# Transformer stack: cross-attention, gated mixing, routed feed-forward, attention, quantised gated MLP

A Trainium2 kernel in Tile, and a series of changes to it. Each change is traced through the code, then its result is given.

The kernel carries 1,024 tokens through its stages as eight groups of 128 rows held in `x`, each stage opening its own pools. TensorE writes products and transposes into PSUM tiles, ScalarE and VectorE evacuate and normalise them, GpSimd works on SBUF tiles, and DMAs from the sync queue move data. In the mixing stage `make_x`, `make_gate` and `make_bc` prepare operands, and a loop over `g` overlaps `decay` and `mixing` of one group with `gated` and `mixed` of the group before, over three `wide` PSUM slots. In the feed-forward stage `route` stores a block mask in the DRAM tile `kept`, and `load_mask` broadcasts rows of it into three `mkp` slots. Semaphores come from the traced reads and writes of each tile, tiles of one tag share its slots, and `pin` is `tc.keep_in_program_order`.

## The inputs

The reference program's inputs, by name, type and shape:

~~~text
x: float32 [16, 64, 512]
ctx_512: float32 [16, 1601, 256]
L0_xattn_Wq: float32 [512, 512]
L0_xattn_bq: float32 [512]
L0_xattn_Wk: float32 [256, 512]
L0_xattn_bk: float32 [512]
L0_xattn_Wv: float32 [256, 512]
L0_xattn_bv: float32 [512]
L0_xattn_Wo: float32 [512, 512]
L0_xattn_bo: float32 [512]
L0_attn_W_logA: float32 [16, 1, 32]
L0_attn_b_logA: float32 [16, 1]
L0_attn_W_XBC: float32 [16, 160, 32]
L0_attn_b_XBC: float32 [16, 160]
L0_attn_W_gate: float32 [16, 32, 32]
L0_attn_b_gate: float32 [16, 32]
L0_attn_W_out: float32 [512, 512]
L0_attn_b_out: float32 [512]
L0_ffn_router_w: float32 [16, 512]
L0_ffn_router_b: float32 [16]
L0_ffn_w1: float32 [2048, 512]
L0_ffn_b1: float32 [2048]
L0_ffn_w2: float32 [512, 2048]
L0_ffn_b2: float32 [512]
L1_xattn_Wq: float32 [512, 512]
L1_xattn_bq: float32 [512]
L1_xattn_Wk: float32 [256, 512]
L1_xattn_bk: float32 [512]
L1_xattn_Wv: float32 [256, 512]
L1_xattn_bv: float32 [512]
L1_attn_Wq: float32 [512, 64]
L1_attn_Wk: float32 [512, 64]
L1_attn_Wv: float32 [512, 512]
L1_ffn_w_gate: float32 [1536, 512]
L1_ffn_w_up: float32 [1536, 512]
L1_ffn_w_down: float32 [512, 1536]
~~~

## The kernel

This version passes the check below. Parts that the changes do not touch are left out, as marked.

~~~python
import math
from contextlib import ExitStack
import concourse.bass as bass
import concourse.tile as tile
from concourse import mybir
from concourse._compat import with_exitstack
from concourse.masks import make_identity
F32 = mybir.dt.float32
AF = mybir.ActivationFunctionType
ALU = mybir.AluOpType
AX = mybir.AxisListType
PSUM = bass.MemoryType.PSUM
P = 128
B, LQ, D = 16, 64, 512
NT = B * LQ
G = NT // P
LK, CD = 1601, 256
KC = (LK + P - 1) // P
FULL = (KC - 1) * P
KQ = ((0, 401), (401, 400), (801, 400), (1201, 400))
KB = ((0, 512), (512, 512), (1024, 512), (1536, 65))
NBLK, TOPK = 16, 4
FI = 1536
FC = FI // P
LN_EPS = 1e-5
NEG = -1.0e30
NORM0 = {18: (0,), 19: (1,), 20: (2,), 21: (3,), 27: (4,), 28: (5,)}
NPREP = 31
RND = 12582912.0
QMAX = 32767.0
# ... lines 31 to 33 left out
def nkeys(c):
    return min(P, LK - c * P)
@with_exitstack
def perceiver_kernel(ctx: ExitStack, tc: tile.TileContext, x_d, ctxT_d, ctx_d, cols_d, rows_d,
# ... lines 38 to 41 left out
    def pool(stack, name, bufs=1, side="left", **kw):
        return stack.enter_context(
            tc.tile_pool(name=name, bufs=bufs, side=side, reuse_waits="tile", **kw))
    def mm(out, lhsT, rhs, start=True, stop=True):
        pe.matmul(out, lhsT=lhsT, rhs=rhs, start=start, stop=stop)
    turn = [0]
    def evac(out, in_):
        turn[0] += 1
        if turn[0] % 2:
            v.tensor_copy(out, in_)
        else:
            s.copy(out, in_)
    const = pool(ctx, "const")
    small = pool(ctx, "small", bufs=4)
    x = const.tile([P, G, D], F32, name="x", tag="x")
    cols = const.tile([P, NCOL], F32, name="cols", tag="cols")
    nc.sync.dma_start(out=cols, in_=cols_d)
    ident = const.tile([P, P], F32, name="ident", tag="ident")
    make_identity(nc, ident)
    eps = const.tile([P, 1], F32, name="eps", tag="eps")
    gp.memset(eps, LN_EPS)
    def col(at, n=1):
        return cols[:, at:at + n]
# ... lines 65 to 67 left out
    def load_w(name, src):
        n = src.shape[1]
        t = wpool.tile([P, n], F32, name=name, tag="w", padded_shape=[P, 2080])
        nc.sync.dma_start(out=t, in_=src)
        return t
    wkv0 = wpool.tile([P, 2048], F32, name="wkv0", tag="w", padded_shape=[P, 2080])
    nc.sync.dma_start(out=wkv0[:, :1024], in_=wkv0_d[:, :1024])
    rows = rpool.tile([P, NROW], F32, name="rows", tag="rows")
    def row(at, n=D):
        return rows[:, at:at + n]
    xnT = const.tile([P, 4, NT], F32, name="xnT", tag="xnT")
    lnp = pool(ctx, "lnp", bufs=2)
    st = const.tile([P, G, 6], F32, name="st", tag="st")
    mv = const.tile([P, G, 2], F32, name="mv", tag="mv")
    rstd = const.tile([P, G], F32, name="rstd", tag="rstd")
    def free(ins):
        return ins
    def ln_stats(g, pin=free):
        pin(v.bn_stats(st[:, g, :], x[:, g, :]))
        pin(v.bn_aggr(mv[:, g, :], st[:, g, :]))
    def ln_scale(g0, g1, pin=free):
        pin(s.activation(rstd[:, g0:g1], mv[:, g0:g1, 1], AF.Sqrt, bias=eps))
        pin(v.reciprocal(rstd[:, g0:g1], rstd[:, g0:g1]))
    def ln_norm(g, pin=free, xn=None):
        if xn is None:
            xn = lnp.tile([P, D], F32, name="xn", tag="xn")
        pin(v.tensor_scalar(xn, x[:, g, :], mv[:, g, 0:1], rstd[:, g:g + 1],
                            ALU.subtract, ALU.mult))
        return xn
    def ln_transpose(g, xn, ps_pool, pin=free, dst=None, seen=None):
        ps = ps_pool.tile([P, 4, P], F32, name="ps", tag="mm")
        for c in range(4):
            pin(pe.transpose(ps[:, c, :], xn[:, c * P:(c + 1) * P], ident))
        dst = xnT if dst is None else dst
        pin(s.copy(dst[:, :, g * P:(g + 1) * P], ps))
        if seen is not None:
            seen(g, ps)
    def ln_out(g, ps_pool, **kw):
        ln_transpose(g, ln_norm(g), ps_pool, **kw)
    def add_rows(bias, g0=0, g1=G):
        for g in range(g0, g1):
            gp.tensor_tensor(x[:, g, :], x[:, g, :], bias, ALU.add)
    dram = pool(ctx, "dram", space=bass.MemoryType.DRAM)
    grid = [dram.tile([P, 512], F32, name=f"grid{n}", tag=f"grid{n}") for n in range(3 * FC)]
# ... lines 112 to 116 left out
    def piece_load(n, prep):
        w = prep.tile([P, 16, 32], F32, name="w", tag="wraw")
        raw[n] = (w, prep.tile([P, 16], F32, name="wsc", tag="wsc"),
                  prep.tile([P, 16], F32, name="winv", tag="winv"))
        nc.sync.dma_start(out=w, in_=pieces[n].rearrange("p (b i) -> p b i", b=16))
    def piece_scale(n, pin=free):
        w, sc, inv = raw[n]
        pin(v.tensor_reduce(sc, w, AX.X, ALU.max, apply_absolute_value=True))
        pin(v.tensor_scalar(sc, sc, 1.0 / 7.0, 1e-12, ALU.mult, ALU.max))
        pin(v.reciprocal(inv, sc))
        pin(gp.tensor_tensor(w, w, inv.unsqueeze(2).to_broadcast([P, 16, 32]), ALU.mult))
    def piece_round(n, pin=free):
        w = raw[n][0]
        pin(v.tensor_scalar(w, w, RND, RND, ALU.add, ALU.subtract))
    def piece_store(n, pin=free):
        w, sc, inv = raw.pop(n)
        pin(gp.tensor_tensor(w, w, sc.unsqueeze(2).to_broadcast([P, 16, 32]), ALU.mult))
        nc.sync.dma_start(out=grid[n], in_=w.rearrange("p b i -> p (b i)"))
    with ExitStack() as st1:
# ... lines 136 to 139 left out
        def load_ctx(b):
            ctxT[b] = ctxp.tile([P, 2, LK], F32, name="ctxT", tag="ctxT")
            nc.sync.dma_start(out=ctxT[b], in_=ctxT_d[b].rearrange("(c p) k -> p c k", p=P))
        ones = qop.tile([P, P], F32, name="ones", tag="ones")
# ... lines 144 to 147 left out
        pin = tc.keep_in_program_order
        def pmm(out, lhsT, rhs, start=True, stop=True):
            pin(pe.matmul(out, lhsT=lhsT, rhs=rhs, start=start, stop=stop))
        kts, vts, sts, first, rms, nms, accs, avs = {}, {}, {}, {}, {}, {}, {}, {}
        def k_proj(u, i, z):
            b, c = u // 2, 2 * (u % 2) + i
            o, n = KQ[z]
            if z == 0:
                kts[u, i] = ktp.tile([P, LK], F32, name="kt", tag="kt")
            ps = ps_mm.tile([P, 512], F32, name="ps", tag="mm")
# ... lines 158 to 161 left out
        def v_proj(u, k):
            n = nkeys(k)
            b, e = u // 2, 256 * (u % 2)
            t = vts[u, k] = vp.tile([P, 256], F32, name="vt", tag="vt")
            ps = ps_mm.tile([P, 256], F32, name="ps", tag="mm")
            for i in range(2):
                pmm(ps[:n, :], ctxT[b][:, i, k * P:k * P + n], wkv0[:, 1, i, e:e + 256],
                    i == 0, i == 1)
            pin(v.tensor_tensor(t[:n, :], ps[:n, :], row(R_BV0 + e, 256)[:n, :], ALU.add))
        def flat(u):
            return sts[u]
        def by_head(t):
            return t.rearrange("p (r i j q) -> p r j i q", r=2, i=2, j=2)
        def scores(u, g):
            ks = range(4 * g, 4 * g + 4)
            last = KC - 1
            if g == 0:
                sts[u] = stp.tile([P, KC, 512], F32, name="st", tag="st")
            st = sts[u]
            sc = [ps_sc.tile([P, 4, 2 * P], F32, name="sc", tag=f"sc{r}") for r in range(2)]
            def one_chunk(out, k):
                n = nkeys(k)
                for i in range(2):
                    for r in range(2):
                        rows_ = slice(64 * r, 64 * r + 64)
                        pmm(out[r][:n, i * P:(i + 1) * P],
                            kts[u, i][rows_, k * P:k * P + n], qds[u % 2][rows_, i, :])
            for k in ks:
                one_chunk([sc[r][:, k - ks[0], :] for r in range(2)], k)
            if last == ks[-1] + 1:
                tail = [ps_mx.tile([P, 2 * P], F32, name="scl", tag="mx"),
                        ps_mm.tile([P, 2 * P], F32, name="scl", tag="mm")]
                one_chunk(tail, last)
            def keep(r):
                pin(s.copy(st[:, ks[0]:ks[-1] + 1, r * 256:(r + 1) * 256], sc[r]))
# ... lines 197 to 212 left out
        def diagonal(u):
            b, c = u // 2, 2 * (u % 2)
            for j in range(4):
                r = slice(32 * j, 32 * j + 32)
                pin(gp.tensor_copy(qds[u % 2][r, :, (j % 2) * LQ:(j % 2 + 1) * LQ],
                                   qo[r, c:c + 2, b * LQ:(b + 1) * LQ]))
        def first_max(u, r):
            if r == 0:
                rms[u] = mxp.tile([P, 2, 512], F32, name="rm", tag="rm")
            half = slice(r * 256, (r + 1) * 256)
            pin(v.tensor_tensor(rms[u][:, :, half], sts[u][:, 0:2, half], first[u][r][:, 2:4, :],
                                ALU.max))
        def last_max(u):
            k = KC - 1
            m = nkeys(k)
            pin(v.tensor_tensor(rms[u][:m, 0], rms[u][:m, 0], sts[u][:m, k, :], ALU.max))
            pin(v.tensor_tensor(rms[u][:, 0], rms[u][:, 0], rms[u][:, 1], ALU.max))
        def maxima(u):
            ps = ps_mx.tile([P, 4, P], F32, name="mt", tag="mx")
            for j in range(4):
                pin(pe.transpose(ps[:, j, :], rms[u][:, 0, j * P:(j + 1) * P], ident))
            nms[u] = mxp.tile([P, 4], F32, name="nm", tag="nm", bufs=2)
            pin(v.tensor_reduce(nms[u], ps, AX.X, ALU.max, negate=True))
        def shift(u):
            nb = ps_mx.tile([P, 4, P], F32, name="nb", tag="mx")
# ... lines 238 to 246 left out
        def exps(u, k):
# ... lines 248 to 253 left out
            if k == 2:
                accs[u] = mxp.tile([P, 2, 512], F32, name="acc", tag="acc")
# ... lines 256 to 260 left out
        def attend(u, i):
            st = sts[u]
            if i == 0:
                avs[u] = ps_av.tile([P, 2, 2, LQ], F32, name="av", tag="av")
# ... lines 265 to 270 left out
        def attend_chunk(u, k):
            st = sts[u]
            n = nkeys(k)
            if k == 0:
                t = ps_sc.tile([P, 2, 512], F32, name="av", tag="sc0")
                avs[u] = [t[:, 0, 0:LQ], t[:, 1, 0:LQ],
                          ps_sc.tile([P, 2, LQ], F32, name="av", tag="sc1")]
# ... lines 278 to 285 left out
        def sum_up(u, t):
            for j in range(4):
                pmm(avs[u][32 * j:32 * j + 32, 1, :, :], ones[:, 0:32],
                    by_head(t)[:, j // 2, j % 2, :, :])
        def divide(u):
            b, hf = u // 2, u % 2
            rs = mxp.tile([P, 2, LQ], F32, name="rs", tag="rs")
            pin(v.reciprocal(rs, avs[u][:, 1]))
            pin(v.tensor_tensor(qo[:, 2 * hf:2 * hf + 2, b * LQ:(b + 1) * LQ], avs[u][:, 0], rs,
                                ALU.mult))
        def project(g, *between):
            po = ps_mm.tile([P, 512], F32, name="ps", tag="mm")
            for i in range(4):
                pmm(po, qo[:, i, g * P:(g + 1) * P], wo0[:, i, :], i == 0, i == 3)
                if i < len(between):
                    between[i]()
            pin(v.tensor_tensor(x[:, g, :], x[:, g, :], po, ALU.add))
        U = 2 * B
        ctxT[0] = ctxp.tile([P, 2, LK], F32, name="ctxT", tag="ctxT")
# ... lines 305 to 318 left out
        with ExitStack() as stq:
            xtp = pool(stq, "xtp0")
            psq = pool(stq, "psq0", bufs=4, space=PSUM)
            xn0 = xtp.tile([P, 4, NT], F32, name="xn0", tag="xn0")
# ... lines 323 to 327 left out
            for h in range(2):
                for e in range(4):
                    ps = psq.tile([P, 512], F32, name="ps", tag="mm")
# ... lines 331 to 335 left out
        wo0 = wpool.tile([P, 4, D], F32, name="wo0", tag="w", padded_shape=[P, 4, 520])
# ... lines 337 to 346 left out
        qds = [mxp.tile([P, 2, P], F32, name="qd", tag=f"qd{i}") for i in range(2)]
# ... lines 348 to 352 left out
        for u in range(U + 1):
            old, new = u >= 1, u < U
            k_at = iter(range(0, KC, 2))
            def next_exps(n):
                for _ in range(n if old else 0):
                    exps(u - 1, next(k_at))
            def next_k(i, z):
                if old and new:
                    k_proj(u, i, z)
            def next_v(*ks):
                for k in ks:
                    v_proj(u, k)
# ... lines 365 to 368 left out
            if u < G:
                pin(gp.tensor_tensor(x[:, u, :], x[:, u, :], row(R_BO0), ALU.add))
            normed = [(g, ln_norm(g, pin)) for g in NORM0.get(u, ())]
            next_k(0, 0)
            if old and new:
                maxima(u - 1)
            next_k(0, 1)
            if not new:
                project(G - 2, lambda: maxima(u - 1), lambda: shift(u - 1))
                divide(u - 2)
                for k in range(0, KC, 2):
# ... lines 380 to 383 left out
                rs = mxp.tile([P, 2, LQ], F32, name="rs", tag="rs")
                pin(v.reciprocal(rs, avs[u - 1][2]))
                for i in range(2):
                    pin(v.tensor_tensor(qo[:, 2 * hf + i, b * LQ:(b + 1) * LQ], avs[u - 1][i],
                                        rs[:, i], ALU.mult))
                break
            if old:
# ... lines 391 to 394 left out
            for g, xn in normed:
                ln_transpose(g, xn, ps_mm, pin)
            next_k(0, 3)
            for z in range(4):
                next_k(1, z)
                next_exps((1, 1, 0, 2)[z])
            if old and u <= NPREP:
                piece_round(u - 1, pin)
            next_v(0, 1)
# ... lines 404 to 410 left out
            g = (u - 2) // 4
            if u >= 2 and (u - 2) % 4 == 3 and g < G - 2:
                project(g)
                ln_stats(g, pin)
                if g in (3, 5):
                    ln_scale(0 if g == 3 else 4, g + 1, pin)
            scores(u, 1)
            if old:
# ... lines 419 to 423 left out
            if u < NPREP:
                piece_scale(u, pin)
            if old and u <= NPREP:
                piece_store(u - 1, pin)
            scores(u, 2)
# ... lines 429 to 433 left out
            next_v(12)
            if u % 2 and u // 2 + 2 < B:
                load_ctx(u // 2 + 2)
        ln_stats(G - 2)
# ... lines 438 to 444 left out
    w1 = w1p.tile([P, 4, 2048], F32, name="w1", tag="w1")
    nc.sync.dma_start(out=w1, in_=w1_d.rearrange("p (c f) -> p c f", c=4))
    rw = w1p.tile([P, 4, NBLK], F32, name="rw", tag="rw")
    nc.sync.dma_start(out=rw, in_=rw_d.rearrange("p (c f) -> p c f", c=4))
    before = w1p.tile([P, NBLK, NBLK], F32, name="before", tag="before")
# ... lines 450 to 452 left out
    rwz = w1p.tile([P, 4, 32], F32, name="rwz", tag="rwz")
    gp.memset(rwz, 0.0)
    gp.tensor_copy(rwz[:, :, :NBLK], rw)
    four = w1p.tile([P, 32], F32, name="four", tag="four")
    v.tensor_reduce(four, ident.rearrange("p (c i) -> p i c", c=4), AX.X, ALU.add)
    with ExitStack() as st2:
        big = pool(st2, "big2")
        upto = big.tile([P, LQ], F32, name="upto", tag="upto")
        later = big.tile([P, P], F32, name="later", tag="later")
# ... lines 462 to 469 left out
        wXA = big.tile([P, 4, 132], F32, name="wXA", tag="wXA")
        nc.sync.dma_start(out=wXA[:, :, 0:128],
                          in_=wm_d[:, 0:512].rearrange("p (c e) -> p c e", c=4))
        nc.sync.dma_start(out=wXA[:, :, 128:132],
                          in_=wm_d[:, 2048:2064].rearrange("p (c e) -> p c e", c=4))
        wB = wm[:, 512:1024].rearrange("p (c e) -> p c e", c=4)
        wC = wm[:, 1024:1536].rearrange("p (c e) -> p c e", c=4)
        wG = wm[:, 1536:2048].rearrange("p (c e) -> p c e", c=4)
        gT = big.tile([P, 4, NT], F32, name="gT", tag="gT")
        X = big.tile([P, G, D], F32, name="X", tag="X")
        la = big.tile([P, G, 16], F32, name="la", tag="la")
        bcp = pool(st2, "bcp")
        tmp = pool(st2, "tmp2", bufs=2)
        ps2 = pool(st2, "ps2", bufs=2, space=PSUM)
        pw2 = pool(st2, "pw2", bufs=3, space=PSUM)
        def wide(name):
            return pw2.tile([P, 2, 512], F32, name=name, tag="wide")
        def make_x(g, mm=mm, pin=free):
            t = slice(g * P, (g + 1) * P)
            ps = wide("pxa")
            for c in range(4):
                mm(ps[:, c // 2, (c % 2) * 132:(c % 2) * 132 + 132], xnT[:, c, t], wXA[:, c, :])
            pv = ps[:, :, 0:264].rearrange("p h (c e) -> p h c e", c=2)
            xb = tmp.tile([P, D], F32, name="xb", tag="xb")
            v.tensor_tensor(xb.rearrange("p (h c e) -> p h c e", h=2, c=2), pv[:, :, :, 0:128],
                            row(R_BX).rearrange("p (h c e) -> p h c e", h=2, c=2), ALU.add)
            pin(s.activation(X[:, g, :], xb, AF.Silu))
            v.tensor_tensor(la[:, g, :].rearrange("p (h c e) -> p h c e", h=2, c=2),
                            pv[:, :, :, 128:132],
                            row(R_BA, 16).rearrange("p (h c e) -> p h c e", h=2, c=2), ALU.add)
        def make_gate(h):
            t = slice(h * 512, (h + 1) * 512)
            for c in range(4):
                ps = ps2.tile([P, 512], F32, name="ps", tag="mm")
                mm(ps, wG[:, c, :], xnT[:, c, t])
                v.tensor_scalar(gT[:, c, t], ps, col(C_BG + c), None, ALU.add)
        bcs = {}
        def make_bc(h, *between):
            BT = bcp.tile([P, 8, 512], F32, name="BT", tag="BT")
            CT = bcp.tile([P, 8, 512], F32, name="CT", tag="CT")
            bcs[h] = BT, CT
            t = slice(h * 512, (h + 1) * 512)
            for c in range(4):
                for i, (t_, w_, b_) in enumerate(((BT, wB, C_BB), (CT, wC, C_BC))):
                    ps = wide("pbc")
                    for r in range(2):
                        k = slice(64 * r, 64 * r + 64)
                        pmm(ps[:, r, :], w_[k, c, :], xnT[k, c, t])
                    for r in range(2):
                        pair = 2 * c + r
                        pin(s.activation(t_[:, pair, :], ps[:, r, :], AF.Silu,
                                         bias=col(b_ + pair)))
                    if 2 * c + i < len(between):
                        between[2 * c + i]()
        shape = [P, 2, 8, LQ]
        upto4 = upto.unsqueeze(1).unsqueeze(1).to_broadcast(shape)
        def decay(g, mm=mm):
            lah = la[:, g, :].rearrange("p (m r) -> p r m", r=2).unsqueeze(3).to_broadcast(shape)
            rt = tmp.tile(shape, F32, name="rt", tag="rt")
            gp.tensor_tensor(rt, upto4, lah, ALU.mult)
            pd = wide("pd")
            for r in range(2):
                mm(pd[:, r, :], later, rt[:, r].rearrange("p m i -> p (m i)"))
            return pd
        def mixing(g, pd):
            BT, CT = bcs[g // 4]
            pg = wide("pg")
            for m in range(8):
                for r in range(2):
                    k = slice(64 * r, 64 * r + 64)
                    for b in range(2):
                        at = (g % 4) * P + 64 * b
                        mm(pg[64 * b:64 * b + 64, r, m * LQ:(m + 1) * LQ],
                           BT[k, m, at:at + LQ], CT[k, m, at:at + LQ])
            ea = tmp.tile(shape, F32, name="ea", tag="ea")
            s.activation(ea.rearrange("p r m i -> p r (m i)"), pd, AF.Exp)
            mt = tmp.tile(shape, F32, name="mt", tag="mt")
            v.tensor_tensor(mt, pg.rearrange("p r (m i) -> p r m i", m=8), upto4, ALU.mult)
            v.tensor_tensor(mt, mt, ea, ALU.mult)
            return mt
        def gated(g, mt, mm=mm):
            py = wide("py")
            pv = py[:, :, 0:256].rearrange("p b (c i) -> p b c i", c=4)
            for c in range(4):
                for b in range(2):
                    k = slice(64 * b, 64 * b + 64)
                    for j in range(4):
                        head = 4 * c + j
                        mm(pv[32 * j:32 * j + 32, b, c, :], X[k, g, head * 32:head * 32 + 32],
                           mt[k, head % 2, head // 2, :])
            gv = gT[:, :, g * P:(g + 1) * P].rearrange("p c (b i) -> p b c i", b=2)
            v.tensor_tensor(gv, gv, pv, ALU.mult)
        def mixed(g, mm=mm):
            po = ps2.tile([P, 512], F32, name="ps", tag="mm")
            for c in range(4):
                mm(po, gT[:, c, g * P:(g + 1) * P], wout[:, c, :], c == 0, c == 3)
            v.tensor_tensor(x[:, g, :], x[:, g, :], po, ALU.add)
            if g != G - 2:
                ln_stats(g)
        for g in range(4):
            make_x(g)
        make_gate(0)
        xns = [ln_norm(g) for g in (G - 2, G - 1)]
        make_bc(0, lambda: None,
                lambda: ln_transpose(G - 2, xns[0], ps2, pin),
                lambda: ln_transpose(G - 1, xns[1], ps2, pin),
                *(lambda g=g: make_x(g, pmm, pin) for g in range(4, G)))
        add_rows(row(R_BOUT))
        make_gate(1)
        mt, xn = None, None
        for g in range(G):
            if g == 4:
                pds = []
                make_bc(1, lambda: None, lambda: gated(g - 1, mt, pmm), lambda: None,
                        lambda: mixed(g - 1, pmm), lambda: None,
                        lambda: pds.append(decay(g, pmm)))
                pd = pds[0]
            else:
                pd = decay(g)
            if g == 1:
                new = mixing(g, pd)
            if g and g != 4:
                gated(g - 1, mt)
            if g >= 2:
                ln_scale(g - 2, g - 1, pin)
                xn = ln_norm(g - 2)
            mt = new if g == 1 else mixing(g, pd)
            if g and g != 4:
                mixed(g - 1)
            if g >= 2:
                ln_transpose(g - 2, xn, ps2)
        gated(G - 1, mt)
        ln_stats(G - 2)
        mixed(G - 1)
        ln_scale(G - 2, G - 1)
        ln_out(G - 2, ps2)
        ln_scale(G - 1, G)
    cT, cN, ctxt, ctxn = {}, {}, {}, {}
    def load_T(g):
        for b in (2 * g, 2 * g + 1) if g < G else ():
            cT[b] = ctxt[g % 2].tile([P, 2, LK], F32, name="cT", tag="cT")
            pin(nc.sync.dma_start(out=cT[b], in_=ctxT_d[b].rearrange("(c p) k -> p c k", p=P)))
    def load_N(g):
        for b in (2 * g, 2 * g + 1) if g < G else ():
            cN[b] = ctxn[g % 2].tile([P, KC, CD], F32, name="cN", tag="cN")
            pin(nc.sync.dma_start(out=cN[b][:, :KC - 1, :],
                                  in_=ctx_d[b, :FULL].rearrange("(p k) c -> p k c", k=KC - 1)))
            pin(nc.sync.dma_start(out=cN[b][:LK - FULL, KC - 1, :], in_=ctx_d[b, FULL:]))
    with ExitStack() as st3:
        big = pool(st3, "big3")
        w2, hT = [], []
        for i in range(4):
            w2.append(big.tile([P, 4, D], F32, name="w2", tag=f"w2{i}"))
            hT.append(big.tile([P, 4, 512], F32, name="hT", tag=f"hT{i}"))
# ... lines 624 to 627 left out
        bias = const.tile([P, 3], F32, name="bias", tag="bias")
        sums = const.tile([P, G + 1], F32, name="sums", tag="sums")
        wb = row(R_BV0)
        kept = dram.tile([NBLK, NT], F32, name="kept", tag="kept")
        st3a = st3.enter_context(ExitStack())
        mkp = pool(st3a, "mkp", bufs=3)
        masks = {}
        tmp = pool(st3a, "tmp3", bufs=2)
        psr = pool(st3, "psr", bufs=2, space=PSUM)
# ... lines 637 to 639 left out
        lg = tmp.tile([P, G, NBLK], F32, name="lg", tag="lg", bufs=1)
        def route(q, mm=mm, pin=free):
            pr = psr.tile([P, 512], F32, name="pr", tag="pr")
            for c in range(4):
                mm(pr[32 * c:32 * c + 32, :], rwz[:, c, :], xnT[:, c, q * 512:(q + 1) * 512])
            lp = tmp.tile([P, 512], F32, name="lp", tag="xn")
            s.copy(lp, pr)
            yield
            pr = psr.tile([P, 4, NBLK], F32, name="pl", tag="pr")
            for k in range(4):
                mm(pr[:, k, :], lp[:, k * P:(k + 1) * P], four[:, :NBLK])
            v.tensor_tensor(lg[:, 4 * q:4 * q + 4, :], pr,
                            row(R_RB, NBLK).unsqueeze(1).to_broadcast([P, 4, NBLK]), ALU.add)
            l4 = lg[:, 4 * q:4 * q + 4, :]
            shape = [P, 4, NBLK, NBLK]
            li = l4.unsqueeze(3).to_broadcast(shape)
            lj = l4.unsqueeze(2).to_broadcast(shape)
            gt = tmp.tile(shape, F32, name="gt", tag="gt", bufs=1)
            eq = tmp.tile(shape, F32, name="eq", tag="eq", bufs=1)
            v.tensor_tensor(gt, lj, li, ALU.is_gt)
            v.tensor_tensor(eq, lj, li, ALU.is_equal)
            v.tensor_tensor(eq, eq, before.unsqueeze(1).to_broadcast(shape), ALU.mult)
            v.tensor_tensor(gt, gt, eq, ALU.add)
            rank = tmp.tile([P, 4, NBLK], F32, name="rank", tag="rank", bufs=1)
            v.tensor_reduce(rank, gt, AX.X, ALU.add)
            v.tensor_scalar(rank, rank, TOPK - 0.5, None, ALU.is_lt)
            yield
            pr = psr.tile([NBLK, 4, P], F32, name="pt", tag="pr")
            for i in range(4):
                pin(pe.transpose(pr[:, i, :], rank[:, i, :], ident))
            keepT = tmp.tile([NBLK, 512], F32, name="keepT", tag="keepT", bufs=1)
            s.copy(keepT, pr.rearrange("p a b -> p (a b)"))
            nc.sync.dma_start(out=kept[:, q * 512:(q + 1) * 512],
                              in_=keepT)
        def load_mask(n):
            q, i = divmod(n, NBLK)
            if q < 2:
                masks[n] = mkp.tile([P, 2, 512], F32, name="mk", tag="mk")
                nc.sync.dma_start(
                    out=masks[n],
                    in_=kept[i:i + 2, q * 512:(q + 1) * 512].partition_broadcast(P))
        wkT = wkv1[:, 0:1024].rearrange("p (c e) -> p c e", c=4)
        wv1 = wkv1[:, 1024:2048].rearrange("p (c e) -> p c e", c=2)
        W = wq1[:, :, 0:CD]
        def fold_weights():
            wqT = [tmp.tile([P, 2, D], F32, name="wqT", tag=n, bufs=1) for n in ("gt", "eq")]
            def part(e):
                return wqT[e // 2][:, e % 2, :]
            for e in range(4):
                ps = ps3.tile([P, 4, P], F32, name="ps", tag="mm")
                for c in range(4):
                    pe.transpose(ps[:, c, :], wq1[:, c, e * P:(e + 1) * P], ident)
                evac(part(e), ps.rearrange("p c d -> p (c d)"))
            ps = ps3.tile([P, D], F32, name="ps", tag="mm")
# ... lines 694 to 697 left out
            for h in range(2):
                ps = ps3.tile([P, 2, CD], F32, name="ps", tag="mm")
# ... lines 700 to 705 left out
        def bias_part(i):
            if i == 0:
                pbs.append(ps3.tile([P, 3], F32, name="pb", tag="mm"))
            for e in range(4):
                mm(pbs[0][:, i:i + 1],
                   wkT[:, e, i * P:(i + 1) * P] if i < 2
                   else col(C_BK1 + e).to_broadcast([P, P]), col(C_BQ1 + e), e == 0, e == 3)
            if i == 2:
                v.tensor_copy(bias, pbs[0])
        pbs = []
        PT = 6
        first = route(0, pmm, pin)
        next(first)
        def masked(q, i):
            h = hT[i // 4][:, i % 4, :]
            v.tensor_tensor(h, h, masks[16 * q + i - i % 2][:, i % 2, :], ALU.mult)
            if i % 2:
                load_mask(16 * q + i + 5)
        def bias_product(g, pin=free):
            xw = lnp.tile([P, D], F32, name="xw", tag="xn")
            gp.tensor_tensor(xw, x[:, g, :], wb, ALU.mult)
            pin(v.tensor_reduce(sums[:, g:g + 1], xw, AX.X, ALU.add))
        for q in range(2):
            t = slice(q * 512, (q + 1) * 512)
            for i in range(NBLK):
                ps = ps3.tile([P, 512], F32, name="ps", tag="mm")
                for c in range(4):
                    (mm if q or i > PT else pmm)(ps, w1[:, c, i * P:(i + 1) * P], xnT[:, c, t],
                                                 c == 0, c == 3)
                h = hT[i // 4][:, i % 4, :]
                s.activation(h, ps, AF.Relu, bias=col(C_B1 + i))
                if q or i > PT:
                    masked(q, i)
                elif i == PT:
                    next(first, None)
                    for n in range(0, 6, 2):
                        load_mask(n)
                    for k in range(PT + 1):
                        masked(q, k)
                elif i == 1:
                    next(first)
                if q and i % 2 == 0 and 2 <= i < 10:
                    ln_out(i // 2 - 1, ps3)
                if q and i % 2 and 2 <= i < 8:
                    bias_part(i // 2 - 1)
                if not q and i == 1:
                    ln_out(G - 1, ps3)
                    add_rows(row(R_B2))
                if not q and i == PT + 1:
                    for _ in route(1):
                        pass
                if not q and 2 <= i < 2 + len(todo):
                    piece_load(todo[i - 2], prep)
                if not q and 3 <= i < 3 + len(todo):
                    piece_scale(todo[i - 3])
                if not q and 4 <= i < 4 + len(todo):
                    piece_round(todo[i - 4])
                    piece_store(todo[i - 4])
# ... lines 764 to 770 left out
            def down(i, k, po):
                mm(po, hT[i // 4][:, i % 4, k * P:(k + 1) * P], w2[i // 4][:, i % 4, :],
                   i == 0, i == NBLK - 1)
            if q == 0:
                for k in range(4):
                    po = ps3.tile([P, 512], F32, name="ps", tag="mm")
# ... lines 777 to 780 left out
            else:
                pos = [ps3.tile([P, 512], F32, name="ps", tag="mm") for k in range(4)]
# ... lines 783 to 793 left out
    with ExitStack() as st4:
# ... lines 795 to 799 left out
        qtT = qp.tile([P, 2, NT], F32, name="qtT", tag="qtT")
        qbk = qp.tile([P, G], F32, name="qbk", tag="qbk")
        def folded_q(h):
            t = slice(h * 512, (h + 1) * 512)
            for c2 in range(2):
                ps = ps_mm.tile([P, 512], F32, name="ps", tag="mm")
                for c in range(4):
                    pmm(ps, W[:, c, c2 * P:(c2 + 1) * P], xnT[:, c, t], c == 0, c == 3)
                s.activation(qtT[:, c2, t], ps, AF.Identity, bias=bias[:, c2:c2 + 1])
        ep4 = pool(st4, "ep4", bufs=2)
# ... lines 810 to 814 left out
        def q_bk(h):
            t = slice(4 * h, 4 * h + 4)
            v.tensor_scalar(qbk[:, t], mv[:, t, 0], sums[:, G:], None, ALU.mult)
            v.tensor_tensor(qbk[:, t], sums[:, t], qbk[:, t], ALU.subtract)
            v.tensor_tensor(qbk[:, t], qbk[:, t], rstd[:, t], ALU.mult)
            v.tensor_scalar(qbk[:, t], qbk[:, t], bias[:, 2:3], None, ALU.add)
        def scores4(g, turns={}, xns=None):
            sc = ps_sc.tile([P, 4 * 512], F32, name="sc", tag="sc")
            for i, (o, n) in enumerate(KB):
                for c in range(2):
                    for r in range(2):
                        b = 2 * g + r
                        pmm(sc[64 * r:64 * r + 64, o:o + n], qtT[:, c, b * LQ:(b + 1) * LQ],
                            cT[b][:, c, o:o + n], c == 0, c == 1)
                for k in turns.get(i, ()):
                    ln_transpose(k, xns[k - 4], ps_mm, pin)
            top = small.tile([P, 1], F32, name="top", tag="top")
            pin(v.tensor_reduce(top, sc[:, :LK], AX.X, ALU.max))
            sh = small.tile([P, 1], F32, name="sh", tag="sh")
            pin(v.tensor_tensor(top, top, qbk[:, g:g + 1], ALU.add))
            pin(v.tensor_tensor(sh, qbk[:, g:g + 1], top, ALU.subtract))
            es4[g] = ep4.tile([P, LK], F32, name="es", tag="es")
            sm4[g] = small.tile([P, 2], F32, name="sm", tag="sm")
# ... lines 838 to 842 left out
        def transpose4(g):
            at = at4[g] = atp4.tile([P, KC, P], F32, name="at", tag="at")
            for k0 in range(0, KC, 4):
                ks = range(k0, min(k0 + 4, KC))
                ps = ps_mm.tile([P, 4, P], F32, name="ps", tag="mm")
                for k in ks:
                    n = nkeys(k)
                    pin(pe.transpose(ps[:n, k - k0, :], es4[g][:, k * P:k * P + n], ident))
                n = nkeys(ks[-1]) if len(ks) == 1 else P
                s.copy(at[:n, k0:k0 + len(ks), :], ps[:n, :len(ks), :])
        def attend4(g):
            u = ps_av.tile([P, CD], F32, name="u", tag="u")
            for k in range(KC):
                n = nkeys(k)
                for r in range(2):
                    pmm(u[64 * r:64 * r + 64, :], at4[g][:n, k, 64 * r:64 * r + 64],
                        cN[2 * g + r][:n, k, :], k == 0, k == KC - 1)
            rs = small.tile([P, 1], F32, name="rs1", tag="rs1")
            v.tensor_tensor(rs, sm4[g][:, 0:1], sm4[g][:, 1:2], ALU.add)
            v.reciprocal(rs, rs)
            us4[g] = ep4.tile([P, CD], F32, name="us", tag="us", bufs=1)
            v.tensor_scalar(us4[g], u, rs, None, ALU.mult)
        def turn4(g):
            ps = ps_mm.tile([P, 2, P], F32, name="ps", tag="mm")
            for c in range(2):
                pin(pe.transpose(ps[:, c, :], us4[g][:, c * P:(c + 1) * P], ident))
            us4[g] = ep4.tile([P, 2, P], F32, name="uT", tag="uT", bufs=1)
            s.copy(us4[g], ps)
        def output4(g):
            po = ps_mm.tile([P, 512], F32, name="ps", tag="mm")
            for c in range(2):
                pmm(po, us4[g][:, c, :], wv1[:, c, :], c == 0, c == 1)
            v.tensor_tensor(x[:, g, :], x[:, g, :], po, ALU.add)
            ln_stats(g)
# ... lines 877 to 879 left out
        xns = atp4.tile([P, KC, P], F32, name="at", tag="at").rearrange("p k r -> p (k r)")
# ... lines 881 to 912 left out
    mx = const.tile([P, 5, 24], F32, name="mx", tag="mx")
    def absmax(i, k, in_):
        axis = AX.XY if len(in_.shape) == 3 else AX.X
        v.tensor_reduce(mx[:, i, k:k + 1], in_, axis, ALU.max, apply_absolute_value=True)
    wug = pool(ctx, "wug", side="right", bufs=2)
    wst = pool(ctx, "wst", side="right", bufs=4)
    wgT = wug.tile([P, 4, FI], F32, name="wgT", tag="wf")
    wuT = wug.tile([P, 4, FI], F32, name="wuT", tag="wf")
    def transposed_grid(n, dst, ps_pool, evac=evac):
        w = wst.tile([P, 512], F32, name="w", tag="wraw")
        nc.sync.dma_start(out=w, in_=grid[n])
        ps = ps_pool.tile([P, 4, P], F32, name="psw", tag="psw")
        for c in range(4):
            pe.transpose(ps[:, c, :], w[:, c * P:(c + 1) * P], ident)
        evac(dst, ps)
    with ExitStack() as st5:
        big = pool(st5, "big5")
        wqk = big.tile([P, 4, P], F32, name="wqk", tag="wqk")
        nc.sync.dma_start(out=wqk, in_=wqk_d.rearrange("p (c e) -> p c e", c=4))
        wv2 = big.tile([P, 4, D], F32, name="wv2", tag="wv2")
        nc.sync.dma_start(out=wv2, in_=wv2_d.rearrange("p (c e) -> p c e", c=4))
        mask5 = big.tile([P, P], F32, name="mask5", tag="mask5")
# ... lines 935 to 938 left out
        QT = big.tile([64, NT], F32, name="QT", tag="QT")
        KT = big.tile([64, NT], F32, name="KT", tag="KT")
        V = big.tile([P, G, D], F32, name="V", tag="V")
# ... lines 942 to 946 left out
        def next_jobs(n):
            for _ in range(n):
                transposed_grid(*jobs.pop(0), psw)
        eT5, rs5 = {}, {}
        def scores5(h):
            t = slice(h * 512, (h + 1) * 512)
            ps = ps5.tile([P, 512], F32, name="ps", tag="mm")
# ... lines 954 to 957 left out
            sc = ps5.tile([P, 4, P], F32, name="sc", tag="mm")
# ... lines 959 to 961 left out
            sm = tmp.tile([P, 4, P], F32, name="sm5", tag="sm5")
            v.tensor_tensor(sm, sc, mask5.unsqueeze(1).to_broadcast([P, 4, P]), ALU.add)
            nm = small.tile([P, 4], F32, name="nm5", tag="nm5")
            v.tensor_reduce(nm, sm, AX.X, ALU.max, negate=True)
            v.tensor_scalar(nm, nm, 0.125, None, ALU.mult)
            den = small.tile([P, 4], F32, name="den", tag="den")
# ... lines 968 to 970 left out
            rs5[h] = small.tile([P, 4], F32, name="rs5", tag="rs5")
            v.reciprocal(rs5[h], den)
            return sm
        def turn5(h, sm):
            ps = ps5.tile([P, 4, P], F32, name="ps", tag="mm")
            for k in range(4):
                pe.transpose(ps[:, k, :], sm[:, k, :], ident)
            eT5[h] = tmp.tile([P, 4, P], F32, name="eT", tag="eT")
            evac(eT5[h], ps)
        def values5(*gs):
            for g in gs:
                ps = ps5.tile([P, 512], F32, name="ps", tag="mm")
                for c in range(4):
                    mm(ps, xnT[:, c, g * P:(g + 1) * P], wv2[:, c, :], c == 0, c == 3)
                evac(V[:, g, :], ps)
                next_jobs(2)
        def attend5(*gs):
            for g in gs:
                h, k = divmod(g, 4)
                po = ps5.tile([P, 512], F32, name="ps", tag="mm")
                mm(po, eT5[h][:, k, :], V[:, g, :])
                v.scalar_tensor_tensor(x[:, g, :], po, rs5[h][:, k:k + 1], x[:, g, :], ALU.mult,
                                       ALU.add)
                ln_stats(g)
        def norm6(g, ps_pool):
            ln_out(g, ps_pool, seen=lambda g, ps: absmax(0, g, ps))
# ... lines 997 to 1020 left out
    with ExitStack() as st6:
        big = pool(st6, "big6")
        gate = big.tile([P, FC, NT], F32, name="gate", tag="gate")
        up = big.tile([P, FC, NT], F32, name="up", tag="up")
        rnd = big.tile([P, 1], F32, name="rnd", tag="rnd")
        neg = big.tile([P, 1], F32, name="neg", tag="neg")
# ... lines 1027 to 1030 left out
        def grid_of(i, n, unit=None):
            m = small.tile([P, 1], F32, name="qm", tag="qm")
            v.tensor_reduce(m, mx[:, i, :n], AX.X, ALU.max)
            pm = psc.tile([P, P], F32, name="pm", tag="pm")
            pe.transpose(pm, m.to_broadcast([P, P]), ident)
            a = small.tile([P, 1], F32, name="qa", tag="qa")
            v.tensor_reduce(a, pm, AX.X, ALU.max)
            st = small.tile([P, 1], F32, name="qs", tag=f"qs{i}", bufs=1)
            inv = small.tile([P, 1], F32, name="qi", tag=f"qi{i}", bufs=1)
# ... lines 1040 to 1046 left out
        with ExitStack() as sta:
# ... lines 1048 to 1059 left out
            def products(i, w_, dst, f):
                for h in range(2):
                    ps = ps6.tile([P, 512], F32, name="ps", tag="mm")
                    for c in range(4):
                        mm(ps, w_[:, c, f * P:(f + 1) * P],
                           xnT[:, c, h * 512:(h + 1) * 512], c == 0, c == 3)
                    s.copy(dst[:, f, h * 512:(h + 1) * 512], ps)
                    absmax(i, 2 * f + h, ps)
            def silu(f):
                gt = gate[:, f, :]
                s.activation(gt, gt, AF.Identity, bias=rnd, scale=ig)
                v.tensor_scalar(gt, gt, RND, None, ALU.subtract)
                sm = tmp.tile([P, NT], F32, name="sm", tag="sm")
                s.activation(sm, gt, AF.Sigmoid, scale=sg)
                v.tensor_scalar(sm, sm, 65535.0 / 65536.0, RND / 65536.0, ALU.min, ALU.add)
                v.scalar_tensor_tensor(gt, sm, RND / 65536.0, gt, ALU.subtract, ALU.mult)
                absmax(3, f, gt)
            def down_weights(f, ps_pool, evac):
                o, k = divmod(f, 3)
                transposed_grid(2 * FC + f, wdT[:, 4 * k:4 * k + 4, o * P:(o + 1) * P], ps_pool,
                                evac)
# ... lines 1081 to 1083 left out
            wdT = wug.tile([P, FC, D], F32, name="wdT", tag="wf")
# ... lines 1085 to 1096 left out
            both = small.tile([P, 1], F32, name="both", tag="both")
# ... lines 1098 to 1114 left out
        def result(g, po):
            ot = tmp.tile([P, D], F32, name="ot", tag="ot")
            v.scalar_tensor_tensor(ot, po, so, x[:, g, :], ALU.mult, ALU.add)
            nc.sync.dma_start(out=out_d[g * P:(g + 1) * P, :], in_=ot)
        pos = [pd6.tile([P, D], F32, name="po", tag="po") for _ in range(G - 1)]
# ... lines 1120 to 1125 left out
        last = psc.tile([P, D], F32, name="po", tag="pm")
# ... lines 1127 to 1131 left out
def _layouts(a):
    import numpy as np
    def rows_p(w):
        n = w.shape[0] // P
        return w.reshape(n, P, -1).transpose(1, 0, 2).reshape(P, -1)
    def cols_p(b):
        return b.reshape(-1, P).T
    def pairs_p(b):
        return b.reshape(8, P).T
    W = a["L0_attn_W_XBC"]
    bX = a["L0_attn_b_XBC"]
    def block_diagonal(w, width):
        out = np.zeros((4, 32, 4, width), w.dtype)
        o = w.shape[1]
        for j in range(4):
            at = (j * o) % width
            out[j, :, :, at:at + o] = w[j::4].transpose(2, 0, 1)
        return out.reshape(P, 4 * width)
# ... lines 1150 to 1184 left out
def kernel(**inputs):
# ... lines 1186 to 1192 left out
    for name, a in _layouts({k: _np.asarray(t) for k, t in inputs.items()}).items():
        arrays[f"in_{name}_dram"] = a
        args.append(nc.dram_tensor(f"in_{name}_dram", a.shape, _mybir.dt.from_np(a.dtype),
                                   kind="ExternalInput").ap())
    args.append(nc.dram_tensor("out_0_dram", (NT, D), F32, kind="ExternalOutput").ap())
# ... lines 1198 to 1202 left out
~~~

## The check

Each version is built for the chip and then run in the instruction-level simulator with its race detector on. The run must end, and the outputs must be finite and agree with the reference within bounds. A version can fail by a data race (a PSUM bank conflict among them), a semaphore race, a deadlock, NaN or inf, wrong values, a read of memory that it has not written, or a refusal by the build. The simulator fills memory that was never written with NaN and refuses most reads of bytes that still belong to an earlier tile. Tile gives a tile its slot at its first write; tiles of one tag take their slots in the order in which the code first writes them, while other ready work may be reordered; a deadlock over slots is found when the kernel is built.

## Change 1, to the kernel above

~~~diff
--- before.py
+++ after.py
@@ -579,22 +579,17 @@
         mt, xn = None, None
         for g in range(G):
             if g == 4:
-                pds = []
-                make_bc(1, lambda: None, lambda: gated(g - 1, mt, pmm), lambda: None,
-                        lambda: mixed(g - 1, pmm), lambda: None,
-                        lambda: pds.append(decay(g, pmm)))
-                pd = pds[0]
-            else:
-                pd = decay(g)
+                make_bc(1)
+            pd = decay(g)
             if g == 1:
                 new = mixing(g, pd)
-            if g and g != 4:
+            if g:
                 gated(g - 1, mt)
             if g >= 2:
                 ln_scale(g - 2, g - 1, pin)
                 xn = ln_norm(g - 2)
             mt = new if g == 1 else mixing(g, pd)
-            if g and g != 4:
+            if g:
                 mixed(g - 1)
             if g >= 2:
                 ln_transpose(g - 2, xn, ps2)
~~~

At `g == 4` the loop now calls `make_bc(1)` alone, and `decay(4)`, `gated(3)` and `mixed(3)` run afterwards in the common path with unpinned matmuls. Two things are to be checked: whether every read of the single-slot `BT` and `CT` by `mixing(3)` precedes their rewriting, and whether the three `wide` slots and `mt` of group 3 serve `make_bc(1)`, `decay(4)`, `gated(3)` and `mixing(4)` without a circular wait.

`bcp` has one slot per tag, so the second `BT` and `CT` reuse the bytes of the first. `bcs[g // 4]` is entry 0 for `mixing(0)` to `mixing(3)` only. `mixing(3)` stands in the iteration `g == 3`, and its `pg` is first written before any `pbc` of `make_bc(1)`, so it already owns a slot. The first `Silu` write into the new `BT` waits for the release of the old tile, which depends on those matmuls. No value is lost.

`pw2` has three slots. Each of the eight `pbc` tiles is freed by its own two `Silu` activations. Then `pd` of group 4 keeps one slot until its `Exp`, `py` of group 3 is freed by `v.tensor_tensor(gv, gv, pv, ALU.mult)`, and `pg` of group 4 takes a third.

`mt` has two slots: group 3 holds one, and group 4 takes that of group 2, last read by `gated(2)` at `g == 3`. With `if g:` on both calls, `gated(3)` and `mixed(3)` run once each, ahead of `ln_scale(3, 4)` at `g == 5`. Every wait points backwards.

Verdict: it passes the check.

Result: the version passed the check.

## Change 2, on top of change 1

~~~diff
--- before.py
+++ after.py
@@ -559,7 +559,7 @@
                            mt[k, head % 2, head // 2, :])
             gv = gT[:, :, g * P:(g + 1) * P].rearrange("p c (b i) -> p b c i", b=2)
             v.tensor_tensor(gv, gv, pv, ALU.mult)
-        def mixed(g, mm=mm):
+        def mixed(g):
             po = ps2.tile([P, 512], F32, name="ps", tag="mm")
             for c in range(4):
                 mm(po, gT[:, c, g * P:(g + 1) * P], wout[:, c, :], c == 0, c == 3)
@@ -569,12 +569,12 @@
         for g in range(4):
             make_x(g)
         make_gate(0)
-        xns = [ln_norm(g) for g in (G - 2, G - 1)]
-        make_bc(0, lambda: None,
-                lambda: ln_transpose(G - 2, xns[0], ps2, pin),
-                lambda: ln_transpose(G - 1, xns[1], ps2, pin),
-                *(lambda g=g: make_x(g, pmm, pin) for g in range(4, G)))
+        make_bc(0)
+        ln_out(G - 2, ps2)
+        ln_out(G - 1, ps2)
         add_rows(row(R_BOUT))
+        for g in range(4, G):
+            make_x(g)
         make_gate(1)
         mt, xn = None, None
         for g in range(G):
~~~

The norms of the last two groups, which stood ahead of `make_bc(0)`, and their transposes and `make_x` for groups 4 to 7, which ran inside it, now follow it unpinned, and `mixed` loses its `mm` parameter. Two things are to be checked: whether `ln_norm` of both groups reads `x` before `add_rows(row(R_BOUT))` changes it, and whether the `xnT` columns of both groups are written before `make_x` and `make_gate(1)` read them.

`ln_out(G - 2, ps2)` and `ln_out(G - 1, ps2)` call `ln_norm`, whose `v.tensor_scalar` reads `x[:, 6, :]` and `x[:, 7, :]` on VectorE. The next line, `add_rows(row(R_BOUT))`, rewrites all eight groups in place on GpSimd. For groups 6 and 7 that is a write traced after a read of the same bytes, so the add waits for the read. Both norms take `x` without the bias.

`ln_transpose` copies the results into `xnT` columns 768 to 895 and 896 to 1023. `make_bc(0)`, now ahead of these copies, reads columns 0 to 511 only. The readers of the new columns, `make_x(6)`, `make_x(7)`, `make_gate(1)` and `make_bc(1)`, are all traced after the copies and depend on them.

`X` and `la` of groups 4 to 7 are still written before the loop, whose first reader of them is `decay(4)`. Both calls of `mixed` pass one argument, and its `mm` resolves to the enclosing function, which was its default before. Every reader meets the same data.

Verdict: it passes the check.

Result: the version passed the check.

## Change 3, on top of change 2

~~~diff
--- before.py
+++ after.py
@@ -484,7 +484,7 @@
         pw2 = pool(st2, "pw2", bufs=3, space=PSUM)
         def wide(name):
             return pw2.tile([P, 2, 512], F32, name=name, tag="wide")
-        def make_x(g, mm=mm, pin=free):
+        def make_x(g):
             t = slice(g * P, (g + 1) * P)
             ps = wide("pxa")
             for c in range(4):
@@ -493,7 +493,7 @@
             xb = tmp.tile([P, D], F32, name="xb", tag="xb")
             v.tensor_tensor(xb.rearrange("p (h c e) -> p h c e", h=2, c=2), pv[:, :, :, 0:128],
                             row(R_BX).rearrange("p (h c e) -> p h c e", h=2, c=2), ALU.add)
-            pin(s.activation(X[:, g, :], xb, AF.Silu))
+            s.activation(X[:, g, :], xb, AF.Silu)
             v.tensor_tensor(la[:, g, :].rearrange("p (h c e) -> p h c e", h=2, c=2),
                             pv[:, :, :, 128:132],
                             row(R_BA, 16).rearrange("p (h c e) -> p h c e", h=2, c=2), ALU.add)
@@ -504,7 +504,7 @@
                 mm(ps, wG[:, c, :], xnT[:, c, t])
                 v.tensor_scalar(gT[:, c, t], ps, col(C_BG + c), None, ALU.add)
         bcs = {}
-        def make_bc(h, *between):
+        def make_bc(h):
             BT = bcp.tile([P, 8, 512], F32, name="BT", tag="BT")
             CT = bcp.tile([P, 8, 512], F32, name="CT", tag="CT")
             bcs[h] = BT, CT
@@ -519,11 +519,9 @@
                         pair = 2 * c + r
                         pin(s.activation(t_[:, pair, :], ps[:, r, :], AF.Silu,
                                          bias=col(b_ + pair)))
-                    if 2 * c + i < len(between):
-                        between[2 * c + i]()
         shape = [P, 2, 8, LQ]
         upto4 = upto.unsqueeze(1).unsqueeze(1).to_broadcast(shape)
-        def decay(g, mm=mm):
+        def decay(g):
             lah = la[:, g, :].rearrange("p (m r) -> p r m", r=2).unsqueeze(3).to_broadcast(shape)
             rt = tmp.tile(shape, F32, name="rt", tag="rt")
             gp.tensor_tensor(rt, upto4, lah, ALU.mult)
@@ -547,7 +545,7 @@
             v.tensor_tensor(mt, pg.rearrange("p r (m i) -> p r m i", m=8), upto4, ALU.mult)
             v.tensor_tensor(mt, mt, ea, ALU.mult)
             return mt
-        def gated(g, mt, mm=mm):
+        def gated(g, mt):
             py = wide("py")
             pv = py[:, :, 0:256].rearrange("p b (c i) -> p b c i", c=4)
             for c in range(4):
@@ -633,13 +631,12 @@
         prep = pool(st3a, "prep", bufs=2)
         todo = list(range(NPREP, 3 * FC))
         lg = tmp.tile([P, G, NBLK], F32, name="lg", tag="lg", bufs=1)
-        def route(q, mm=mm, pin=free):
+        def route(q):
             pr = psr.tile([P, 512], F32, name="pr", tag="pr")
             for c in range(4):
                 mm(pr[32 * c:32 * c + 32, :], rwz[:, c, :], xnT[:, c, q * 512:(q + 1) * 512])
             lp = tmp.tile([P, 512], F32, name="lp", tag="xn")
             s.copy(lp, pr)
-            yield
             pr = psr.tile([P, 4, NBLK], F32, name="pl", tag="pr")
             for k in range(4):
                 mm(pr[:, k, :], lp[:, k * P:(k + 1) * P], four[:, :NBLK])
@@ -658,10 +655,9 @@
             rank = tmp.tile([P, 4, NBLK], F32, name="rank", tag="rank", bufs=1)
             v.tensor_reduce(rank, gt, AX.X, ALU.add)
             v.tensor_scalar(rank, rank, TOPK - 0.5, None, ALU.is_lt)
-            yield
             pr = psr.tile([NBLK, 4, P], F32, name="pt", tag="pr")
             for i in range(4):
-                pin(pe.transpose(pr[:, i, :], rank[:, i, :], ident))
+                pe.transpose(pr[:, i, :], rank[:, i, :], ident)
             keepT = tmp.tile([NBLK, 512], F32, name="keepT", tag="keepT", bufs=1)
             s.copy(keepT, pr.rearrange("p a b -> p (a b)"))
             nc.sync.dma_start(out=kept[:, q * 512:(q + 1) * 512],
@@ -708,14 +704,9 @@
             if i == 2:
                 v.tensor_copy(bias, pbs[0])
         pbs = []
-        PT = 6
-        first = route(0, pmm, pin)
-        next(first)
-        def masked(q, i):
-            h = hT[i // 4][:, i % 4, :]
-            v.tensor_tensor(h, h, masks[16 * q + i - i % 2][:, i % 2, :], ALU.mult)
-            if i % 2:
-                load_mask(16 * q + i + 5)
+        route(0)
+        for n in range(0, 6, 2):
+            load_mask(n)
         def bias_product(g, pin=free):
             xw = lnp.tile([P, D], F32, name="xw", tag="xn")
             gp.tensor_tensor(xw, x[:, g, :], wb, ALU.mult)
@@ -725,20 +716,13 @@
             for i in range(NBLK):
                 ps = ps3.tile([P, 512], F32, name="ps", tag="mm")
                 for c in range(4):
-                    (mm if q or i > PT else pmm)(ps, w1[:, c, i * P:(i + 1) * P], xnT[:, c, t],
-                                                 c == 0, c == 3)
+                    mm(ps, w1[:, c, i * P:(i + 1) * P], xnT[:, c, t], c == 0, c == 3)
                 h = hT[i // 4][:, i % 4, :]
                 s.activation(h, ps, AF.Relu, bias=col(C_B1 + i))
-                if q or i > PT:
-                    masked(q, i)
-                elif i == PT:
-                    next(first, None)
-                    for n in range(0, 6, 2):
-                        load_mask(n)
-                    for k in range(PT + 1):
-                        masked(q, k)
-                elif i == 1:
-                    next(first)
+                v.tensor_tensor(h, h, masks[16 * q + i - i % 2][:, i % 2, :],
+                                ALU.mult)
+                if i % 2:
+                    load_mask(16 * q + i + 5)
                 if q and i % 2 == 0 and 2 <= i < 10:
                     ln_out(i // 2 - 1, ps3)
                 if q and i % 2 and 2 <= i < 8:
@@ -746,9 +730,8 @@
                 if not q and i == 1:
                     ln_out(G - 1, ps3)
                     add_rows(row(R_B2))
-                if not q and i == PT + 1:
-                    for _ in route(1):
-                        pass
+                if not q and i == 3:
+                    route(1)
                 if not q and 2 <= i < 2 + len(todo):
                     piece_load(todo[i - 2], prep)
                 if not q and 3 <= i < 3 + len(todo):
~~~

`route` becomes a plain unpinned function called before the `w1` loop and at `i == 3`, masks apply at every step, and `make_bc` keeps `pmm` but drops `between`. Two things are to be checked: whether `xnT` for groups 4 to 7 is complete when `route(1)` reads it, and whether the three `mkp` slots rotate so that each mask is loaded from written `kept` and released after both its uses.

In the mixing loop `ln_transpose(g - 2, xn, ps2)` at `g` 6 and 7 writes the `xnT` columns of groups 4 and 5, and `ln_out(G - 2, ps2)` after the loop writes group 6. Group 7 comes from `ln_out(G - 1, ps3)` at `q == 0`, `i == 1`. `route(1)` stands at `i == 3`, so its matmuls on columns 512 to 1023 are traced after all four copies and depend on them, pinned or not.

Without `yield`, each call of `route` runs whole and stores its half of `kept`. `load_mask(0)`, `load_mask(2)` and `load_mask(4)` fill the three `mkp` slots after `route(0)`. Mask n serves steps n and n + 1; at the odd step, after the second product, `load_mask(16 * q + i + 5)` asks for mask n + 6, which takes the slot of mask n.

Argument 16 arises at `i == 11`, after `route(1)`. The last load is 30, since 32 gives a `q` of 2 and `if q < 2` skips it. Sixteen loads serve 32 steps. The two `make_bc` calls pass no callbacks, so dropping `between` removes no work.

Verdict: it passes the check.

Result: the version passed the check.
